# A change to a kernel

A Trainium2 kernel in Tile. Each change is traced through the code before it is run; then its result is given, and at the end why.

## The inputs

From the reference program:

~~~python
kernel_name = 'mk_adj_preln_d2_adj_512_87f22c'
def setup_inputs(seed: int = 0):
    np.random.seed(seed)
    _w = jnp.asarray
    def _rec_inputs():
        import jax
        import jax.numpy as jnp
        _gk = jax.random.key(seed)
        x = -0.0002928 + 1 * jax.random.normal(jax.random.fold_in(_gk, 1), (64, 256, 512), jnp.float32)
        _w = (1.0 + jnp.arange(256, dtype=jnp.float32)) ** -0.5
        _w = _w / _w.mean()
        _pij = jnp.clip(0.015625 * _w[:, None] * _w[None, :], 0.0, 1.0)
        _a = jax.random.uniform(jax.random.fold_in(_gk, 2), (64, 256, 256)) < _pij
        adj = _a
        return x, adj
    x, adj = _rec_inputs()
    def _L0_gnn_setup():
        import jax, jax.numpy as jnp
        import numpy as np
        QUERY_DIM = 512
        HEADS = 4
        DIM_HEAD = 64
        INNER = HEADS * DIM_HEAD
        B, N = (4, 2048)
        key = jax.random.key(seed)
        ks = jax.random.split(key, 6)
        s = 1.0 / np.sqrt(QUERY_DIM)
        x = jax.random.normal(ks[0], (B, N, QUERY_DIM), dtype=jnp.float32)
        adjacency_mask = jax.random.randint(ks[1], (B, N, N), 0, 2) > 0
        Wq = jax.random.normal(ks[2], (QUERY_DIM, INNER), dtype=jnp.float32) * s
        Wk = jax.random.normal(ks[3], (QUERY_DIM, INNER), dtype=jnp.float32) * s
        Wv = jax.random.normal(ks[4], (QUERY_DIM, INNER), dtype=jnp.float32) * s
        Wo = jax.random.normal(ks[5], (INNER, QUERY_DIM), dtype=jnp.float32) * (1.0 / np.sqrt(INNER))
        bo = jnp.zeros((QUERY_DIM,), dtype=jnp.float32)
        return {'x': x, 'adjacency_mask': adjacency_mask, 'Wq': Wq, 'Wk': Wk, 'Wv': Wv, 'Wo': Wo, 'bo': bo}
    _L0_gnn_all = _L0_gnn_setup()
    _L0_gnn_in = {k: v for k, v in _L0_gnn_all.items() if k in ('Wq', 'Wk', 'Wv', 'Wo', 'bo', )}
    del _L0_gnn_all
    def _L1_gnn_setup():
        import jax, jax.numpy as jnp
        import numpy as np
        EMB = 512
        HEADS = 8
        HEAD_DIM = 64
        INNER = HEADS * HEAD_DIM
        B, S = (2, 2048)
        SCALE = HEAD_DIM ** (-0.5)
        MIN_SCORE = -1000000000.0
        LN_EPS = 1e-05
        key = jax.random.key(seed)
        ks = jax.random.split(key, 6)
        x = jax.random.normal(ks[0], (B, S, EMB), dtype=jnp.float32)
        graph_mask = jax.random.uniform(ks[1], (B, S, S)) < 0.05
        gamma = jnp.ones((EMB,), jnp.float32)
        beta = jnp.zeros((EMB,), jnp.float32)
        w_qkv = jax.random.normal(ks[2], (3 * INNER, EMB), jnp.float32) * EMB ** (-0.5)
        w_out = jax.random.normal(ks[3], (EMB, INNER), jnp.float32) * INNER ** (-0.5)
        b_out = jnp.zeros((EMB,), jnp.float32)
        return {'x': x, 'graph_mask': graph_mask, 'gamma': gamma, 'beta': beta, 'w_qkv': w_qkv, 'w_out': w_out, 'b_out': b_out}
    _L1_gnn_all = _L1_gnn_setup()
    _L1_gnn_in = {k: v for k, v in _L1_gnn_all.items() if k in ('gamma', 'beta', 'w_qkv', 'w_out', 'b_out', )}
    del _L1_gnn_all
    return {
        "x": x,
        "adj": adj,
        "L0_gnn_Wq": _L0_gnn_in["Wq"],
        "L0_gnn_Wk": _L0_gnn_in["Wk"],
        "L0_gnn_Wv": _L0_gnn_in["Wv"],
        "L0_gnn_Wo": _L0_gnn_in["Wo"],
        "L0_gnn_bo": _L0_gnn_in["bo"],
        "L1_gnn_gamma": _L1_gnn_in["gamma"],
        "L1_gnn_beta": _L1_gnn_in["beta"],
        "L1_gnn_w_qkv": _L1_gnn_in["w_qkv"],
        "L1_gnn_w_out": _L1_gnn_in["w_out"],
        "L1_gnn_b_out": _L1_gnn_in["b_out"],
    }
~~~

## The kernel

This version passes the check below. Parts that the changes do not touch are left out, as marked.

~~~python
from contextlib import ExitStack
import concourse.bass as bass
import concourse.tile as tile
from concourse import mybir
from concourse.masks import make_identity
from concourse._compat import with_exitstack
FP = mybir.dt.float32
BF = mybir.dt.bfloat16
U8 = mybir.dt.uint8
I32 = mybir.dt.int32
AF = mybir.ActivationFunctionType
ALU = mybir.AluOpType
EPS = 1e-5
BIG = 1e30
SMAX = 3e38
LIMIT = 1e20
@with_exitstack
def general_path(
    ctx: ExitStack,
    tc: tile.TileContext,
    x: bass.AP,
    adj: bass.AP,
# ... lines 23 to 33 left out
):
    nc = tc.nc
    P = 128
    B, N, D = x.shape
    DH = 64
    G = 2
    NIC = N // P
    NT = G * NIC
    T = G * N
    NC = D // P
    I0 = wq.shape[1]
    I1 = w_out.shape[1]
    PR0, PR1 = I0 // P, I1 // P
    SCALE = DH ** -0.5
    const = ctx.enter_context(tc.tile_pool(name="gconst", bufs=1))
    io = ctx.enter_context(tc.tile_pool(name="gio", bufs=1))
    act = ctx.enter_context(tc.tile_pool(name="gact", bufs=1))
    sm = ctx.enter_context(tc.tile_pool(name="gsm", bufs=2))
    stat = ctx.enter_context(tc.tile_pool(name="gstat", bufs=2))
    ps_sc = ctx.enter_context(tc.tile_pool(name="gps_sc", bufs=3, space=bass.MemoryType.PSUM))
    ps_pt = ctx.enter_context(tc.tile_pool(name="gps_pt", bufs=2, space=bass.MemoryType.PSUM))
    ps_mm = ctx.enter_context(tc.tile_pool(name="gps_mm", bufs=3, space=bass.MemoryType.PSUM))
    ident = const.tile([P, P], FP, name="ident")
    make_identity(nc, ident)
    offdiag = const.tile([P, NIC, N], FP, name="offdiag")
# ... lines 59 to 63 left out
    mhalf = const.tile([P, NT], FP, name="mhalf")
    nc.gpsimd.memset(mhalf, -0.5)
    wqkv0 = const.tile([P, NC, 3, I0], FP, name="wqkv0")
    for k, w in enumerate((wq, wk, wv)):
        nc.scalar.dma_start(wqkv0[:, :, k, :], w.rearrange("(c p) o -> p c o", p=P))
    wo0 = const.tile([P, PR0, D], FP, name="wo0")
    nc.scalar.dma_start(wo0, wo.rearrange("(c p) o -> p c o", p=P))
    def row(v, name):
        t = const.tile([P, D], FP, name=name)
        nc.scalar.dma_start(t, bass.AP(tensor=v.tensor, offset=v.offset, ap=[[0, P], [1, D]]))
        return t
    bo_b = row(bo, "bo_b")
    bout_b = row(b_out, "bout_b")
    gb = const.tile([P, 2, NC], FP, name="gb")
    wqkv1 = const.tile([P, NC, 3 * I1], FP, name="wqkv1")
    wo1 = const.tile([P, PR1, D], FP, name="wo1")
    def late_weights():
        gbr = const.tile([2 * NC, P], FP, name="gbr")
        nc.scalar.dma_start(gbr[:NC], gamma.rearrange("(c p) -> c p", p=P))
        nc.scalar.dma_start(gbr[NC:], beta.rearrange("(c p) -> c p", p=P))
        pg = ps_mm.tile([P, 2, NC], FP, name="mm")
        nc.tensor.transpose(pg.rearrange("p a c -> p (a c)"), gbr, ident[:2 * NC, :2 * NC])
        nc.vector.tensor_copy(gb, pg)
        for src, dst in ((w_qkv, wqkv1), (w_out, wo1)):
            rows, nin = src.shape[0] // P, src.shape[1] // P
            for r0 in range(0, rows, 4):
                wr = act.tile([P, 4, src.shape[1]], FP, name="wr", tag=("h1", "oT1")[r0 // 4 % 2])
                nc.scalar.dma_start(wr, src[r0 * P:(r0 + 4) * P].rearrange("(r p) i -> p r i", p=P))
                for c in range(nin):
                    pw = ps_mm.tile([P, 4 * P], FP, name="mm")
# ... lines 94 to 98 left out
    def moments(src, name):
        mv = stat.tile([P, NT, 2], FP, name=name)
        for t in range(NT):
            bs = stat.tile([P, 6], FP, name="bs")
            nc.vector.bn_stats(bs, src[:, t, :])
            nc.vector.bn_aggr(mv[:, t, :], bs)
        return mv
    def rsqrt(var, name):
        r = stat.tile([P, NT], FP, name=name)
        nc.gpsimd.tensor_tensor(r, var, mhalf, ALU.pow)
        return r
    def center_scale(dst, src, mv, r):
        for t in range(NT):
            nc.vector.tensor_scalar(
                dst[:, t, :], src[:, t, :], mv[:, t, 0:1], r[:, t:t + 1],
                op0=ALU.subtract, op1=ALU.mult,
            )
    def transposed(h, name, evacuate):
        hT = act.tile([P, NC, T], FP, name=name)
        for c in range(NC):
            ph = ps_mm.tile([P, T], FP, name="mm")
            for t in range(NT):
                nc.tensor.transpose(ph[:, t * P:(t + 1) * P], h[:, t, c * P:(c + 1) * P], ident)
            evacuate(hT[:, c, :], ph, c)
        return hT
    def project(hT, w, inner, lyr):
        pairs = inner // P
        qT = act.tile([P, pairs, T], FP, name=f"qT{lyr}")
        kT = act.tile([P, pairs, T], FP, name=f"kT{lyr}")
        v = act.tile([P, NT, inner], FP, name=f"v{lyr}")
        for pr in range(pairs):
            for k, dst in ((0, qT), (1, kT)):
                pp = ps_mm.tile([P, T], FP, name="mm")
# ... lines 132 to 137 left out
        for t in range(NT):
            pv = ps_mm.tile([P, T], FP, name="mm")
# ... lines 140 to 146 left out
    def probs(qT, kT, neg, g, pr):
        sc = [ps_sc.tile([P, NIC, N], FP, name="sc") for _ in range(2)]
# ... lines 149 to 156 left out
        pm = sm.tile([P, 2, NIC, N], FP, name="pm")
        st = stat.tile([P, 3, 2, NIC], FP, name="st")
# ... lines 159 to 176 left out
    def weigh(pm, v, oT, g, pr):
        pT = sm.tile([P, 2, NIC, N], FP, name="pT")
        for e in range(2):
            pp = ps_pt.tile([P, NIC, N], FP, name="pt")
# ... lines 181 to 186 left out
        po = ps_mm.tile([P, T], FP, name="mm")
# ... lines 188 to 195 left out
    def attend(qkv, neg, pairs, lyr):
        qT, kT, v = qkv
        oT = act.tile([P, pairs, T], FP, name=f"oT{lyr}")
# ... lines 199 to 208 left out
    def combine(oT, w, pairs, res):
        for t in range(NT):
            po = ps_mm.tile([P, T], FP, name="mm")
            for pr in range(pairs):
                nc.tensor.matmul(
                    po[:, :D], oT[:, pr, t * P:(t + 1) * P], w[:, pr, :],
                    start=(pr == 0), stop=(pr == pairs - 1),
                )
            nc.vector.tensor_tensor(res[:, t, :], po[:, :D], res[:, t, :], ALU.add)
    def prepare(xt, ad):
        n0 = io.tile([P, NT, N], FP, name="n0")
        nc.gpsimd.tensor_scalar(n0, ad, -1.0, BIG, op0=ALU.add, op1=ALU.mult)
        n1 = io.tile([P, NT, N], FP, name="n1")
# ... lines 222 to 226 left out
        ve = stat.tile([P, NT], FP, name="ve0")
        nc.vector.tensor_scalar(ve, mv[:, :, 1], EPS, None, op0=ALU.add)
        h = act.tile([P, NT, D], FP, name="h0")
# ... lines 230 to 232 left out
        hT = transposed(
            h, "hT0", lambda d, p, c: nc.scalar.activation(d, p, AF.Relu)
        )
        qkv = project(hT, lambda c, k: wqkv0[:, c, k, :], I0, 0)
        return n0, n1, qkv
    def layer1_front(x1):
        mv = moments(x1, "mv1")
        ge = act.tile([P, NT, D], FP, name="h1")
# ... lines 241 to 245 left out
        ve = stat.tile([P, NT], FP, name="ve1")
# ... lines 247 to 252 left out
    def layer1_project(ge):
        hT = transposed(
            ge, "hT1",
            lambda d, p, c: nc.vector.tensor_scalar(
                d, p, gb[:, 0, c:c + 1], gb[:, 1, c:c + 1], op0=ALU.mult, op1=ALU.add
            ),
        )
        return project(hT, lambda c, k: wqkv1[:, c, k * I1:(k + 1) * I1], I1, 1)
    late_weights()
    with tc.For_i(0, B, G) as first:
        graphs = bass.ds(first, G)
        xt = io.tile([P, NT, D], FP, name="xt")
        nc.sync.dma_start(xt, x[graphs].rearrange("g (t p) d -> p (g t) d", p=P))
        ad = io.tile([P, NT, N], U8, name="ad")
        nc.sync.dma_start(ad, adj[graphs].rearrange("g (t p) j -> p (g t) j", p=P))
        n0, n1, qkv0 = prepare(xt, ad)
        oT0 = attend(qkv0, n0, PR0, 0)
        combine(oT0, wo0, PR0, xt)
        qkv1 = layer1_project(layer1_front(xt))
        oT1 = attend(qkv1, n1, PR1, 1)
# ... lines 273 to 293 left out
):
    nc = tc.nc
    P = 128
    B, N, D = x.shape
    DH = 64
    G = 2
    NSTEP = B // G
    NIC = N // P
    NT = G * NIC
    T = G * N
    NC = D // P
    I0 = wq.shape[1]
    I1 = w_out.shape[1]
    PR0, PR1 = I0 // P, I1 // P
    SCALE = DH ** -0.5
    const = ctx.enter_context(tc.tile_pool(name="const", bufs=1))
    io = ctx.enter_context(tc.tile_pool(name="io", bufs=2))
    act = ctx.enter_context(tc.tile_pool(name="act", bufs=1))
    sm = ctx.enter_context(tc.tile_pool(name="sm", bufs=2))
    stat = ctx.enter_context(tc.tile_pool(name="stat", bufs=4))
    dram = ctx.enter_context(tc.tile_pool(name="dram", bufs=2, space=bass.MemoryType.DRAM))
    ps_sc = ctx.enter_context(tc.tile_pool(name="ps_sc", bufs=4, space=bass.MemoryType.PSUM))
    ps_mm = ctx.enter_context(tc.tile_pool(name="ps_mm", bufs=1, space=bass.MemoryType.PSUM))
    ctx.enter_context(tc.manual_schedule(engines={mybir.EngineType.PE, mybir.EngineType.DVE, mybir.EngineType.Activation, mybir.EngineType.Pool}))
    banks, held = ["m0", "m1", "m2", "m3"], set()
    def mm_tile(shape, dt=FP, hold=False):
        tag = next(b for b in banks if b not in held)
        banks.remove(tag)
        banks.append(tag)
        if hold:
            held.add(tag)
        return ps_mm.tile(shape, dt, name="mm", tag=tag)
    identb = const.tile([P, P], BF, name="identb")
    nc.vector.tensor_copy(identb, ident)
    offdiag = const.tile([P, G, P], BF, name="offdiag")
    for g in range(G):
        nc.vector.tensor_scalar(offdiag[:, g, :], ident, -1.0, 1.0, op0=ALU.mult, op1=ALU.add)
    ones = const.tile([P, 32], FP, name="ones")
    nc.vector.memset(ones, 1.0)
    mhalf = const.tile([P, NT], FP, name="mhalf")
    nc.gpsimd.memset(mhalf, -0.5)
    NB = 7
    A_OF = {(0, 0): 0, (0, 1): 1, (1, 0): 2, (1, 1): 3}
    B_OF = ((0, 8, 7), (1, 3, 1))
    PRODUCT = {1: (0, 0), 2: (1, 1), 3: (6, 2), 4: (3, 6), 5: (2, 3), 6: (4, 4), 7: (5, 5)}
    def weight_sum(eng, w, i):
        n, a, b, op = (
            (5, 0, 2, ALU.subtract), (2, 2, 3, ALU.add), (4, 2, 0, ALU.subtract), (6, 1, 4, ALU.subtract),
        )[i]
        eng.tensor_tensor(w[:, n], w[:, a], w[:, b], op)
    def act_sums0(b, eng=nc.gpsimd):
        eng.tensor_tensor(b[:, 3], b[:, 7], b[:, 0], ALU.subtract)
    def act_sums1(b, eng=nc.gpsimd):
        eng.tensor_tensor(b[:, 4], b[:, 2], b[:, 3], ALU.subtract)
        eng.tensor_tensor(b[:, 5], b[:, 2], b[:, 7], ALU.subtract)
        eng.tensor_tensor(b[:, 6], b[:, 1], b[:, 4], ALU.subtract)
    H0, H1, HD = I0 // 2, I1 // 2, D // 2
    HC, HP1 = NC // 2, PR1 // 2
    wqk0 = const.tile([P, NB, HC, 2, H0], FP, name="wqk0")
    wv0 = const.tile([P, NC, I0], FP, name="wv0")
    wo0 = const.tile([P, PR0, D], FP, name="wo0")
    wqkv1 = const.tile([P, NB, HC, 3, H1], FP, name="wqkv1")
    wo1 = const.tile([P, NB, HP1, HD], FP, name="wo1")
    bo_b = const.tile([P, D], FP, name="bo_b")
    bout_b = const.tile([P, D], FP, name="bout_b")
    gb = const.tile([P, 2, NC], FP, name="gb")
    def first_weights():
        for i in range(2):
            for k, w in enumerate((wq, wk)):
                nc.sync.dma_start(
                    wqk0[:, 2 * i:2 * i + 2, :, k, :].rearrange("p j c o -> p (j c) o"),
                    w[:, i * H0:(i + 1) * H0].rearrange("(c p) o -> p c o", p=P),
                )
        nc.scalar.dma_start(wv0, wv.rearrange("(c p) o -> p c o", p=P))
        nc.scalar.dma_start(wo0, wo.rearrange("(c p) o -> p c o", p=P))
        for v, t in ((bo, bo_b), (b_out, bout_b)):
            nc.scalar.dma_start(t, bass.AP(tensor=v.tensor, offset=v.offset, ap=[[0, P], [1, D]]))
        gbr = sm.tile([2 * NC, P], FP, name="gbr", tag="inv", bufs=1)
        nc.scalar.dma_start(gbr[:NC], gamma.rearrange("(c p) -> c p", p=P))
        nc.scalar.dma_start(gbr[NC:], beta.rearrange("(c p) -> c p", p=P))
        return gbr
    def gamma_beta(gbr):
        pg = mm_tile([P, 2, NC])
        nc.tensor.transpose(pg.rearrange("p a c -> p (a c)"), gbr, ident[:2 * NC, :2 * NC])
        nc.vector.tensor_copy(gb, pg)
    def weight_loads():
        pair = act.tile([P, 2, 4, D], FP, name="wr", tag="oT1")
        blocks = [
            pair[:, 0], pair[:, 1],
            act.tile([P, 4, D], FP, name="wr", tag="v1"), io.tile([P, 4, D], FP, name="wr", tag="xt"),
        ]
        for n, wr in enumerate(blocks):
            src, r0 = (w_qkv, 4 * n) if n < 3 else (w_out, 0)
            nc.scalar.dma_start(wr, src[r0 * P:(r0 + 4) * P].rearrange("(r p) i -> p r i", p=P))
        return blocks
    def weight_block(wr, n, c):
        pw = mm_tile([P, 4 * P])
        for r in range(4):
            nc.tensor.transpose(pw[:, r * P:(r + 1) * P], wr[:, r, c * P:(c + 1) * P], ident)
        for i in range(2):
            blk = A_OF[i, c // HC]
            dst = wqkv1[:, blk, c % HC, n, :] if n < 3 else wo1[:, blk, c % HC, :]
            copy = nc.vector.tensor_copy if i == 0 and c % 2 == 0 else nc.scalar.copy
            copy(dst, pw[:, i * H1:(i + 1) * H1])
    S = [dict() for _ in range(NSTEP)]
    def load_h(s):
        h = act.tile([P, NT, D], FP, name="h")
        src = x[s * G:(s + 1) * G].rearrange("g (t p) d -> p (g t) d", p=P)
        if s == 0:
            for t in range(NT):
                nc.sync.dma_start(h[:, t, :], src[:, t, :])
        else:
            nc.sync.dma_start(h, src)
        ad = io.tile([P, NT, N], U8, name="ad", bufs=1)
        nc.sync.dma_start(ad, adj[s * G:(s + 1) * G].rearrange("g (t p) j -> p (g t) j", p=P))
        S[s].update(h=h, ad=ad)
    def load_x(s):
        xt = io.tile([P, NT, D], FP, name="xt")
        nc.sync.dma_start(xt, x[s * G:(s + 1) * G].rearrange("g (t p) d -> p (g t) d", p=P))
        S[s]["xt"] = xt
    def first_bias(s):
        xt = S[s]["xt"]
        for t in range(NT):
            nc.gpsimd.tensor_tensor(xt[:, t, :], xt[:, t, :], bo_b, ALU.add)
    def adjacency_cast(s):
        S[s]["adb"] = act.tile([P, NT, N], BF, name="adb", tag="ab")
        nc.gpsimd.tensor_copy(S[s]["adb"], S[s]["ad"])
    def neighbours(s, g):
        st = S[s]
        if g == 0:
            st["any"] = stat.tile([P, NT], FP, name="any_of", bufs=2)
        rows = slice(g * NIC, (g + 1) * NIC)
        nc.vector.tensor_reduce(
            st["any"][:, rows], st["ad"][:, rows], axis=mybir.AxisListType.X, op=ALU.max
        )
    def spread_neighbours(s):
        row = dram.tile([NT, P], FP, name="row")
        nc.sync.dma_start(row.rearrange("t p -> p t"), S[s]["any"])
        ne = S[s]["ne"] = act.tile([P, T], FP, name="ne")
        nc.sync.dma_start(ne, bass.AP(tensor=row.tensor, offset=row.offset, ap=[[0, P], [1, T]]))
    def adjacency_turn(s):
        adb = S[s]["adb"]
        pa = mm_tile([P, NIC, G, N], BF)
        for g in range(G):
            for kc in range(NIC):
                for ic in range(NIC):
                    nc.tensor.transpose(
                        pa[:, kc, g, ic * P:(ic + 1) * P],
                        adb[:, g * NIC + ic, kc * P:(kc + 1) * P], identb,
                    )
        S[s]["adT"] = act.tile([P, NIC, G, N], BF, name="adT", tag="ab")
        nc.scalar.copy(S[s]["adT"], pa)
    def masks(s):
        st = S[s]
        adT = st["adT"]
        n1 = st["n1"] = act.tile([P, NIC, G, N], BF, name="n1", bufs=3)
        n0 = st["n0"] = act.tile([P, NIC, G, N], BF, name="n0")
        nc.gpsimd.tensor_scalar(n1, adT, -1.0, BIG, op0=ALU.add, op1=ALU.mult)
        for kc in range(NIC):
            nc.gpsimd.tensor_tensor(
                n0[:, kc].rearrange("p g n -> p (g n)"),
                n1[:, kc].rearrange("p g n -> p (g n)"), st["ne"], ALU.mult,
            )
        for kc in range(NIC):
            v = n1[:, kc, :, kc * P:(kc + 1) * P]
            nc.gpsimd.tensor_tensor(v, v, offdiag, ALU.mult)
    def moments(mv, src, t):
        bs = stat.tile([P, 6], FP, name="bs")
        nc.vector.bn_stats(bs, src[:, t, :])
        nc.vector.bn_aggr(mv[:, t, 0:2], bs)
    def row_scales(s, var):
        st = S[s]
        st["r"] = stat.tile([P, NT], FP, name="r", bufs=3)
        st["mr"] = stat.tile([P, NT], FP, name="mr", bufs=3)
        nc.gpsimd.tensor_tensor(st["r"], var, mhalf, ALU.pow)
        nc.gpsimd.tensor_scalar(
            st["mr"], st["mean"][:, :, 0], -1.0, 0.0, op0=ALU.mult, op1=ALU.add
        )
        nc.gpsimd.tensor_tensor(st["mr"], st["mr"], st["r"], ALU.mult)
    def scale_row(s, t):
        h, r, mr = S[s]["h"], S[s]["r"][:, t:t + 1], S[s]["mr"][:, t:t + 1]
        if s == 0 and t % 2:
            nc.vector.tensor_scalar(h[:, t, :], h[:, t, :], r, mr, op0=ALU.mult, op1=ALU.add)
        else:
            nc.scalar.activation(h[:, t, :], h[:, t, :], AF.Identity, bias=mr, scale=r)
    def norm0(s, t):
        st = S[s]
        if t == 0:
            st["mean"] = stat.tile([P, NT, 2], FP, name="mv0", bufs=2)
        moments(st["mean"], st["h"], t)
        if t == NT - 1:
            ve = stat.tile([P, NT], FP, name="ve0", bufs=2)
            nc.gpsimd.tensor_scalar(
                ve, st["mean"][:, :, 1], EPS, 1.0, op0=ALU.add, op1=ALU.mult
            )
            row_scales(s, ve)
    def norm1(s, t):
        st, x1 = S[s], S[s]["xt"]
        if t == 0:
            st["mv"] = stat.tile([P, NT, 3], FP, name="mv1", bufs=2)
            st["mean"] = stat.tile([P, NT, 2], FP, name="mg", bufs=2)
            st["h"] = act.tile([P, NT, D], FP, name="h")
        mv, h = st["mv"], st["h"]
        moments(mv, x1, t)
        nc.scalar.mul(mv[:, t, 2:3], mv[:, t, 0:1], -1.0)
        nc.scalar.activation(h[:, t, :], x1[:, t, :], AF.Relu, bias=mv[:, t, 2:3])
    def second_bias(s, t):
        x1 = S[s]["xt"]
        nc.gpsimd.tensor_tensor(x1[:, t, :], x1[:, t, :], bout_b, ALU.add)
    def norm1_rest(s, t):
        st = S[s]
        mv, mg, h = st["mv"], st["mean"], st["h"]
        moments(mg, h, t)
        if t == NT - 1:
            ve = stat.tile([P, NT], FP, name="ve1", bufs=2)
            nc.gpsimd.tensor_scalar(ve, mv[:, :, 1], EPS, EPS, op0=ALU.add, op1=ALU.mult)
            nc.gpsimd.tensor_tensor(ve, ve, mg[:, :, 1], ALU.add)
            row_scales(s, ve)
    def transpose_h(s, lyr, c):
        st = S[s]
        if c == 0:
            st["hT"] = act.tile([P, NB + 1, HC, N], FP, name="hT")
        ph = mm_tile([P, G, N])
        pv = ph.rearrange("p g n -> p (g n)")
        for t in range(NT):
            nc.tensor.transpose(pv[:, t * P:(t + 1) * P], st["h"][:, t, c * P:(c + 1) * P], ident)
        b0, b1, step = B_OF[c // HC]
        dst = st["hT"][:, b0:b1:step, c % HC, :]
        if lyr == 0:
            nc.scalar.activation(dst, ph, AF.Relu)
        else:
            nc.scalar.activation(
                dst, ph, AF.Identity, bias=gb[:, 1, c:c + 1], scale=gb[:, 0, c:c + 1]
            )
    def evacuate(n, bank, region):
        r11, r12, r21, r22 = region
        add = nc.vector.tensor_tensor
        if n == 1:
            nc.scalar.copy(r21, bank)
        elif n == 6:
            add(r21, bank, r21, ALU.add)
        elif n == 5:
            add(r22, bank, r21, ALU.add)
        elif n == 7:
            add(r22, bank, r22, ALU.add)
        elif n == 2:
            nc.scalar.copy(r11, bank)
        elif n == 3:
            add(r12, bank, r21, ALU.add)
        else:
            add(r21, bank, r21, ALU.add)
    def accumulate(n, bank, region, u, last):
        r11, r12, r21, r22 = region
        add = nc.vector.tensor_tensor
        if n == 1:
            nc.scalar.copy(u, bank)
        elif n == 6:
            add(u, bank, u, ALU.add)
        elif n in (5, 7):
            add(r22, bank, r22, ALU.add)
        elif n == 2:
            add(r11, bank, r11, ALU.add)
        elif n == 4:
            add(r21, bank, r21, ALU.add)
        else:
            add(r12, bank, r12, ALU.add)
        sums = SUM_U_LAST if last else SUM_U
        if n in sums:
            r = region[sums[n]]
            (nc.vector if last else nc.gpsimd).tensor_tensor(r, r, u, ALU.add)
    SUM_U = {7: 3, 3: 1, 4: 2}
    SUM_U_LAST = {6: 1, 7: 3, 4: 2}
    SHARED = {2: 1, 4: 7, 3: 5}
    def bank_of(st, key, n, width):
        if n not in SHARED:
            hold = n in SHARED.values()
            bank = mm_tile([P, 2, width], hold=hold)
            if hold:
                st[key, n] = bank, banks[-1]
            return bank, True
        bank, tag = st.pop((key, SHARED[n]))
        held.remove(tag)
        banks.remove(tag)
        banks.append(tag)
        return bank, False
    def project_qk(s, lyr, a, n):
        st = S[s]
        half, w = (PR0, PR1)[lyr] // 2, (wqk0, wqkv1)[lyr]
        if n == 1:
            for pr in (a, a + half):
                st["qk", lyr, pr] = sm.tile([P, 2, T], FP, name="qk", bufs=3)
        t0, t1 = st["qk", lyr, a], st["qk", lyr, a + half]
        bank, first = bank_of(st, ("qk", a), n, N)
        wa, ba = PRODUCT[n]
        for k in range(2):
            for c in range(HC):
                nc.tensor.matmul(
                    bank[:, k, :], w[:, wa, c, k, a * P:(a + 1) * P], st["hT"][:, ba, c, :],
                    start=first and (k, c) == (0, 0), stop=(k, c) == (1, HC - 1),
                    skip_group_check=True,
                )
        def rest():
            evacuate(n, bank, (t0[:, :, :N], t0[:, :, N:], t1[:, :, :N], t1[:, :, N:]))
            if lyr == 0 and n in (3, 4):
                t = t0 if n == 3 else t1
                nc.gpsimd.tensor_tensor(t[:, 0, :], t[:, 0, :], st["ne"], ALU.mult)
        return rest
    def token_rows(out_tile, width):
        return [
            out_tile[:, j * NIC:(j + 1) * NIC, i * width:(i + 1) * width]
            for i in range(2) for j in range(2)
        ]
    def project_v0(s, t):
        st = S[s]
        if t == 0:
            st["v0"] = act.tile([P, NT, I0], FP, name="v0")
        bank = mm_tile([P, I0])
        for c in range(NC):
# ... lines 612 to 616 left out
            )
        return lambda: nc.scalar.copy(st["v0"][:, t, :], bank)
    def project_v1(s, n):
        st = S[s]
        if n == 1:
            st["v1"] = act.tile([P, NT, I1], FP, name="v1")
        bank, first = bank_of(st, "v", n, H1)
        wa, ba = PRODUCT[n]
        for t in range(NIC):
            for c in range(HC):
                nc.tensor.matmul(
                    bank[:, t, :], st["hT"][:, ba, c, t * P:(t + 1) * P], wqkv1[:, wa, c, 2, :],
                    start=first and (t, c) == (0, 0), stop=(t, c) == (NIC - 1, HC - 1),
                    skip_group_check=True,
                )
        return lambda: evacuate(n, bank, token_rows(st["v1"], H1))
    def combine0(s, t):
        st = S[s]
        bank = mm_tile([P, D])
        for pr in range(PR0):
            nc.tensor.matmul(
                bank, st["oT0"][:, pr, t // NIC, t % NIC * P:(t % NIC + 1) * P], wo0[:, pr, :],
                start=(pr == 0), stop=(pr == PR0 - 1),
            )
        return lambda: nc.vector.tensor_tensor(st["xt"][:, t, :], bank, st["xt"][:, t, :], ALU.add)
    def combine1(s, n):
        st = S[s]
        if n == 1:
            st["u"] = sm.tile([P, NIC, HD], FP, name="u", bufs=1)
        bank, first = bank_of(st, "c", n, HD)
        wa, ba = PRODUCT[n]
        for t in range(NIC):
            for c in range(HP1):
                nc.tensor.matmul(
                    bank[:, t, :], st["oT1"][:, ba, c, t * P:(t + 1) * P], wo1[:, wa, c, :],
                    start=first and (t, c) == (0, 0), stop=(t, c) == (NIC - 1, HP1 - 1),
                    skip_group_check=True,
                )
        return lambda: accumulate(n, bank, token_rows(st["xt"], HD), st["u"], s == NSTEP - 1)
    def store_block(s, i, j):
        rows, cols = slice(j * NIC, (j + 1) * NIC), slice(i * HD, (i + 1) * HD)
        nc.sync.dma_start(
            out[s * G + j, :, cols].rearrange("(t p) d -> p t d", p=P), S[s]["xt"][:, rows, cols]
        )
    def store(s):
        nc.sync.dma_start(
            out[s * G:(s + 1) * G].rearrange("g (t p) d -> p (g t) d", p=P), S[s]["xt"]
        )
    units = [0]
    def scores(s, lyr, pr):
        st = S[s]
        qk = st.pop(("qk", lyr, pr))
        sc = [[ps_sc.tile([P, NIC, N], FP, name="sc") for e in range(2)] for g in range(G)]
        for g in range(G):
# ... lines 671 to 678 left out
        p = [sm.tile([P, G, NIC, N], FP, name="p", bufs=4) for _ in range(2)]
        pd = sm.tile([P, 2, G, N], FP, name="pd", bufs=1)
        st["sc", lyr, pr], st["p", lyr, pr] = sc, (p, pd)
    def mask_scores(s, lyr, pr, g):
        st = S[s]
        sc, (p, pd), neg = st["sc", lyr, pr][g], st["p", lyr, pr], st[f"n{lyr}"]
        for e in range(2):
            nc.vector.tensor_tensor(p[e][:, g], sc[e], neg[:, :, g, :], ALU.add)
    def exponentials(s, lyr, pr, g):
        p, pd = S[s]["p", lyr, pr]
        for e in range(2):
            nc.scalar.activation(p[e][:, g], p[e][:, g], AF.Exp, scale=SCALE)
    def engine_of(s, lyr, pr):
        return nc.vector if (s, lyr) == (NSTEP - 1, 1) and pr in (1, 3) else nc.gpsimd
    def key_halves(s, lyr, pr, e):
        p, pd = S[s]["p", lyr, pr]
        engine_of(s, lyr, pr).tensor_tensor(pd[:, e], p[e][:, :, 0, :], p[e][:, :, 1, :], ALU.add)
    def weigh(s, lyr, pr, first):
        st = S[s]
        p, pd = st.pop(("p", lyr, pr))
        po = ps_sc.tile([P, G, N], FP, name="sc")
        for g in range(G):
            for kc in range(NIC):
                for r0 in range(0, P, 32):
                    nc.tensor.matmul(
                        po[r0:r0 + 32, g, :],
                        st[f"v{lyr}"][:, g * NIC + kc, pr * P + r0:pr * P + r0 + 32],
                        p[r0 // DH][:, g, kc, :], start=(kc == 0), stop=(kc == NIC - 1),
                    )
        if lyr == 0:
            if first:
                st["oT0"] = act.tile([P, PR0, G, N], FP, name="oT0")
            dst = st["oT0"][:, pr]
        else:
            if first:
                st["oT1"] = act.tile([P, NB + 1, HP1, N], FP, name="oT1")
            b0, b1, step = B_OF[pr // HP1]
            dst = st["oT1"][:, b0:b1:step, pr % HP1, :]
        nc.scalar.copy(dst, po)
        sums = mm_tile([P, N])
        for g in range(G):
            for e in range(2):
                r0 = 32 * (2 * g + e)
                nc.tensor.matmul(
                    sums[r0:r0 + 32, :], ones, pd[:, e, g, :], start=True, stop=True
                )
        st["dst", lyr, pr] = dst, sums
    def invert(s, lyr, pr):
        st = S[s]
        dst, sums = st["dst", lyr, pr]
        inv = sm.tile([P, N], FP, name="inv", bufs=1)
        for i in range(2):
# ... lines 731 to 736 left out
        invb = sm.tile([P, G, N], FP, name="invb", bufs=1)
        for g in range(G):
            for e in range(2):
                r0 = 32 * (2 * g + e)
                for d0 in range(e * DH, (e + 1) * DH, 32):
                    queue = nc.scalar if d0 % DH and (s, lyr, pr) == (NSTEP - 1, 1, 3) else nc.sync
                    queue.dma_start(invb[d0:d0 + 32, g, :], inv[r0:r0 + 32, :])
        st["dst", lyr, pr] = dst, invb
    def normalise(s, lyr, pr):
        dst, invb = S[s].pop(("dst", lyr, pr))
        engine_of(s, lyr, pr).tensor_tensor(dst, dst, invb, ALU.mult)
    PERIOD = 6.13
    LAST = 0.001
    events = []
    def at(period, place, fn, *args):
        events.append((period * PERIOD + place, len(events), fn, args))
    def at_dense(period, place, length, fn, *args):
        rest = []
        at(period, place, lambda: rest.append(fn(*args)))
        at(period, place + length - LAST, lambda: rest[0]())
    def at_set(period, place, order, fn, *args):
        for i, n in enumerate(order):
            at_dense(period, place + i / 7, 1 / 7, fn, *args, n)
    SET = (1, 6, 5, 2, 7, 3, 4)
    SETC = (1, 5, 2, 6, 7, 3, 4)
    def visit(period, w, prev, cur):
        w -= 0.0003
        if 0 <= prev[0] < NSTEP:
            at(period, w, weigh, *prev)
            last = prev[:2] == (NSTEP - 1, 1)
            at(period, w + (0.05 if last and prev[2] in (1, 3) else 0), invert, *prev[:3])
            at(period, w + (0.63 if prev[1:3] == (1, 1) else 0.55), normalise, *prev[:3])
        if 0 <= cur[0] < NSTEP:
            at(period, w, scores, *cur)
            at(period, w, mask_scores, *cur, 0)
            at(period, w + 0.05, exponentials, *cur, 0)
            at(period, w + 1 / 7, mask_scores, *cur, 1)
            at(period, w + 0.18, exponentials, *cur, 1)
            at(period, w + 0.2, key_halves, *cur, 0)
            at(period, w + 0.3, key_halves, *cur, 1)
    AT_C0, AT_Q0, AT_V0, AT_H1, AT_C1 = 3.0, 3.57, 4.57, 5.13, 5.131
    for s in range(-1, NSTEP):
        p = s
        if s >= 0:
            visit(p, 0.0, (s + 1, 0, 0, True), (s + 1, 0, 1))
            visit(p, 1.0, (s + 1, 0, 1, False), (s, 1, 0))
        visit(p, 2.0, (s, 1, 0, True), (s, 1, 2))
        visit(p, 3.0, (s, 1, 2, False), (s, 1, 1))
        visit(p, AT_Q0 + 2 / 7, (s, 1, 1, False), (s, 1, 3))
        if s >= 0:
            visit(p, AT_V0, (s, 1, 3, False), (s + 2, 0, 0))
    visit(-2, AT_V0, (-1, 0, 0, True), (0, 0, 0))
    visit(-2, AT_H1, (0, 0, 0, True), (0, 0, 1))
    visit(-2, AT_H1 + 0.67, (0, 0, 1, False), (-1, 0, 0))
    visit(-1, 2.3, (-1, 0, 0, False), (1, 0, 0))
    for s in range(NSTEP):
        p = s - 2
        if s == 1:
            p -= 3.93 / PERIOD
        at(p - 1 if s != 1 else -2, 5.7 if s != 1 else 3.2, load_h, s)
        at(p, (2.9, 2.4)[s] if s < 2 else 0.2, adjacency_cast, s)
        for t in range(NT):
            at(p, 0.5 + 0.4 * t if s != 1 else 1.8 + 0.2 * t, norm0, s, t)
            at(p, 2.3 + 0.1 * t if s != 1 else 2.6 + 0.1 * t, scale_row, s, t)
        for g in range(G):
            at(p, (1.8, 2.7)[s] if s < 2 else 0.58 + 0.14 * g, neighbours, s, g)
        at(p, (1.81, 2.71)[s] if s < 2 else 0.75, spread_neighbours, s)
        at(p, (3.146, 3.584)[s] if s < 2 else 2.2, adjacency_turn, s)
        at(p, (3.3, 3.727)[s] if s < 2 else 2.75, masks, s)
        for c in range(NC):
            at(p, AT_C0 + 0.14 * (c // 2) + 0.001 * c, transpose_h, s, 0, c)
        at(p, AT_C0 + 0.1, lambda s=s: act_sums0(S[s]["hT"]))
        at(p, AT_C0 + 0.2, lambda s=s: act_sums1(S[s]["hT"]))
        at_set(p, AT_Q0 if s != 1 else 3.3, SET, project_qk, s, 0, 0)
        for t in range(NT):
            at_dense(p, AT_V0 + 0.14 * t, 0.14, project_v0, s, t)
        p = s - 1
        if s == 0:
            p -= 2.23 / PERIOD
        at(p, 1.0 if s else 0.0, load_x, s)
        at(p, 1.8 if s else 0.8, first_bias, s)
        for t in range(NT):
            at_dense(p, AT_C0 + 0.01 + 0.14 * t, 0.14, combine0, s, t)
            at(p, AT_C0 + 0.3 + 0.14 * t, norm1, s, t)
            at(p, (3.55, 3.7, 4.05, 4.2)[t], norm1_rest, s, t)
            at(p, 3.62 + 0.08 * t, second_bias, s, t)
            at(p, 4.5 + 0.1 * t, scale_row, s, t)
        for c in range(NC):
            at(p, AT_H1 + 0.0001 * c, transpose_h, s, 1, c)
        at(p, AT_C1 + 0.15, lambda s=s: act_sums0(S[s]["hT"]))
        at(p, AT_C1 + 0.5, lambda s=s: act_sums1(S[s]["hT"]))
        p = s
        at_set(p, 0.0, SET, project_qk, s, 1, 0)
        at_set(p, 1.0, SET, project_v1, s)
        at_set(p, 2.0, SET, project_qk, s, 1, 1)
        at(p, 4.55, lambda s=s: act_sums0(S[s]["oT1"], engine_of(s, 1, 1)))
        if s < NSTEP - 1:
            at(p, AT_C1 + 0.1, lambda s=s: act_sums1(S[s]["oT1"]))
            at_set(p, AT_C1, SETC, combine1, s)
            at(p, 6.3, store, s)
        else:
            at(p, AT_C1 + 0.4, lambda s=s: act_sums1(S[s]["oT1"], nc.vector))
            at_set(p, AT_C1, (1, 5, 2, 3, 6, 7, 4), combine1, s)
            for n, (i, j) in enumerate(((0, 0), (0, 1), (1, 1), (1, 0))):
                at(p, AT_C1 + (3, 6, 6, 7)[n] / 7, store_block, s, i, j)
    gbr, blocks = [], []
    at(-3, 5.71, lambda: gbr.append(first_weights()))
    for i in range(4):
        at(-2, 2.75, weight_sum, nc.vector, wqk0, i)
    at(-2, 3.5, lambda: blocks.extend(weight_loads()))
    at(-2, AT_V0 + 0.2, lambda: gamma_beta(gbr[0]))
    for i in range(16):
        place = 3.3 - 3.93 + 1 / 7 - 0.0005 if i < 4 else 0.2 + 0.07 * i if i < 8 else 1.34 + 0.1 * (i - 8)
        at(-1, place, lambda i=i: weight_block(blocks[i // 4], i // 4, i % 4))
    for i in range(4):
        at(-1, 0.1 + 0.01 * i, weight_sum, nc.vector, wqkv1[:, :, :, 0, :], i)
        at(-1, 1.0 + 0.01 * i, weight_sum, nc.vector, wqkv1[:, :, :, 1, :], i)
        at(0, 0.2 + i / 7, weight_sum, nc.vector, wqkv1[:, :, :, 2, :], i)
        at(0, 1.3 + 0.5 * i, weight_sum, nc.gpsimd, wo1, i)
    for _, _, fn, args in sorted(events, key=lambda e: e[:2]):
        fn(*args)
def kernel_body(tc, *args):
    nc = tc.nc
    B, N, _ = args[0].shape
    P = 128
    with tc.tile_pool(name="guard", bufs=1) as guard:
        extremes = guard.tile([P, B // 2 * 6], FP, name="extremes")
        ident = guard.tile([P, P], FP, name="ident")
        make_identity(nc, ident)
        fast_path(tc, *args, ident, extremes)
        safe = guard.tile([1, 1], I32, name="safe")
        with tc.tile_pool(name="gps", bufs=1, space=bass.MemoryType.PSUM) as ps:
            top = guard.tile([P, 1], FP, name="top")
            nc.vector.tensor_reduce(top, extremes, axis=mybir.AxisListType.X, op=ALU.max)
            row = ps.tile([1, P], FP, name="row")
            nc.tensor.transpose(row, top, ident)
            all_top = guard.tile([1, 1], FP, name="all_top")
# ... lines 874 to 878 left out
_INS = ['x', 'adj', 'L0_gnn_Wq', 'L0_gnn_Wk', 'L0_gnn_Wv', 'L0_gnn_Wo', 'L0_gnn_bo',
        'L1_gnn_gamma', 'L1_gnn_beta', 'L1_gnn_w_qkv', 'L1_gnn_w_out', 'L1_gnn_b_out']
_OUTS = [((64, 256, 512), 'float32')]
def kernel(**inputs):
# ... lines 883 to 889 left out
    for name in _INS:
        a = _np.ascontiguousarray(inputs[name])
        arrays[f"in_{name}_dram"] = a
        args.append(nc.dram_tensor(f"in_{name}_dram", a.shape, _mybir.dt.from_np(a.dtype), kind="ExternalInput").ap())
    for i, (shape, dtype) in enumerate(_OUTS):
        dt = _mybir.dt.from_np(_np.dtype(dtype))
        args.append(nc.dram_tensor(f"out_{i}_dram", shape, dt, kind="ExternalOutput").ap())
# ... lines 897 to 902 left out
~~~

## The check

Each version is built for the chip and then run in the instruction-level simulator with its race detector on. The run must end, and the outputs must be finite and agree with the reference within bounds. A version can fail by a data race, a semaphore race, a deadlock, NaN or inf, wrong values, a read of memory that it has not written, or a refusal by the build. The simulator fills memory that was never written with NaN and refuses most reads of bytes that still belong to an earlier tile. Tile gives a tile its slot at its first write; tiles of one tag take their slots in the order in which the code first writes them, while other ready work may be reordered; a deadlock over slots is found when the kernel is built.

## Change 1, to the kernel above

~~~diff
--- before.py
+++ after.py
@@ -335,6 +335,7 @@
     NB = 7
     A_OF = {(0, 0): 0, (0, 1): 1, (1, 0): 2, (1, 1): 3}
     B_OF = ((0, 8, 7), (1, 3, 1))
+    O_OF = ((0, 6, 5), (1, 3, 1))
     PRODUCT = {1: (0, 0), 2: (1, 1), 3: (6, 2), 4: (3, 6), 5: (2, 3), 6: (4, 4), 7: (5, 5)}
     def weight_sum(eng, w, i):
         n, a, b, op = (
@@ -342,16 +343,16 @@
         )[i]
         eng.tensor_tensor(w[:, n], w[:, a], w[:, b], op)
     def act_sums0(b, eng=nc.gpsimd):
-        eng.tensor_tensor(b[:, 3], b[:, 7], b[:, 0], ALU.subtract)
+        eng.tensor_tensor(b[:, 3], b[:, 7 if b.shape[1] > NB else 5], b[:, 0], ALU.subtract)
     def act_sums1(b, eng=nc.gpsimd):
         eng.tensor_tensor(b[:, 4], b[:, 2], b[:, 3], ALU.subtract)
-        eng.tensor_tensor(b[:, 5], b[:, 2], b[:, 7], ALU.subtract)
+        eng.tensor_tensor(b[:, 5], b[:, 2], b[:, 7 if b.shape[1] > NB else 5], ALU.subtract)
         eng.tensor_tensor(b[:, 6], b[:, 1], b[:, 4], ALU.subtract)
     H0, H1, HD = I0 // 2, I1 // 2, D // 2
-    HC, HP1 = NC // 2, PR1 // 2
+    HC, HP0, HP1 = NC // 2, PR0 // 2, PR1 // 2
     wqk0 = const.tile([P, NB, HC, 2, H0], FP, name="wqk0")
     wv0 = const.tile([P, NC, I0], FP, name="wv0")
-    wo0 = const.tile([P, PR0, D], FP, name="wo0")
+    wo0 = const.tile([P, NB, HP0, HD], FP, name="wo0")
     wqkv1 = const.tile([P, NB, HC, 3, H1], FP, name="wqkv1")
     wo1 = const.tile([P, NB, HP1, HD], FP, name="wo1")
     bo_b = const.tile([P, D], FP, name="bo_b")
@@ -365,7 +366,11 @@
                     w[:, i * H0:(i + 1) * H0].rearrange("(c p) o -> p c o", p=P),
                 )
         nc.scalar.dma_start(wv0, wv.rearrange("(c p) o -> p c o", p=P))
-        nc.scalar.dma_start(wo0, wo.rearrange("(c p) o -> p c o", p=P))
+        for i in range(2):
+            nc.scalar.dma_start(
+                wo0[:, 2 * i:2 * i + 2].rearrange("p j c o -> p (j c) o"),
+                wo[:, i * HD:(i + 1) * HD].rearrange("(c p) o -> p c o", p=P),
+            )
         for v, t in ((bo, bo_b), (b_out, bout_b)):
             nc.scalar.dma_start(t, bass.AP(tensor=v.tensor, offset=v.offset, ap=[[0, P], [1, D]]))
         gbr = sm.tile([2 * NC, P], FP, name="gbr", tag="inv", bufs=1)
@@ -421,15 +426,15 @@
     def neighbours(s, g):
         st = S[s]
         if g == 0:
-            st["any"] = stat.tile([P, NT], FP, name="any_of", bufs=2)
+            st["any"] = stat.tile([P, NT], BF, name="any_of", bufs=2)
         rows = slice(g * NIC, (g + 1) * NIC)
         nc.vector.tensor_reduce(
             st["any"][:, rows], st["ad"][:, rows], axis=mybir.AxisListType.X, op=ALU.max
         )
     def spread_neighbours(s):
-        row = dram.tile([NT, P], FP, name="row")
+        row = dram.tile([NT, P], BF, name="row")
         nc.sync.dma_start(row.rearrange("t p -> p t"), S[s]["any"])
-        ne = S[s]["ne"] = act.tile([P, T], FP, name="ne")
+        ne = S[s]["ne"] = act.tile([P, T], BF, name="ne")
         nc.sync.dma_start(ne, bass.AP(tensor=row.tensor, offset=row.offset, ap=[[0, P], [1, T]]))
     def adjacency_turn(s):
         adb = S[s]["adb"]
@@ -458,13 +463,13 @@
             v = n1[:, kc, :, kc * P:(kc + 1) * P]
             nc.gpsimd.tensor_tensor(v, v, offdiag, ALU.mult)
     def moments(mv, src, t):
-        bs = stat.tile([P, 6], FP, name="bs")
+        bs = stat.tile([P, 6], FP, name="bs", bufs=2)
         nc.vector.bn_stats(bs, src[:, t, :])
         nc.vector.bn_aggr(mv[:, t, 0:2], bs)
     def row_scales(s, var):
         st = S[s]
-        st["r"] = stat.tile([P, NT], FP, name="r", bufs=3)
-        st["mr"] = stat.tile([P, NT], FP, name="mr", bufs=3)
+        st["r"] = stat.tile([P, NT], FP, name="r", bufs=2)
+        st["mr"] = stat.tile([P, NT], FP, name="mr", bufs=2)
         nc.gpsimd.tensor_tensor(st["r"], var, mhalf, ALU.pow)
         nc.gpsimd.tensor_scalar(
             st["mr"], st["mean"][:, :, 0], -1.0, 0.0, op0=ALU.mult, op1=ALU.add
@@ -482,14 +487,15 @@
             st["mean"] = stat.tile([P, NT, 2], FP, name="mv0", bufs=2)
         moments(st["mean"], st["h"], t)
         if t == NT - 1:
-            ve = stat.tile([P, NT], FP, name="ve0", bufs=2)
+            ve = stat.tile([P, NT], FP, name="ve", bufs=2)
             nc.gpsimd.tensor_scalar(
                 ve, st["mean"][:, :, 1], EPS, 1.0, op0=ALU.add, op1=ALU.mult
             )
             row_scales(s, ve)
-    def norm1(s, t):
-        st, x1 = S[s], S[s]["xt"]
-        if t == 0:
+    NORM1 = (2, 3, 0, 1)
+    def norm1(s, k):
+        st, x1, t = S[s], S[s]["xt"], NORM1[k]
+        if k == 0:
             st["mv"] = stat.tile([P, NT, 3], FP, name="mv1", bufs=2)
             st["mean"] = stat.tile([P, NT, 2], FP, name="mg", bufs=2)
             st["h"] = act.tile([P, NT, D], FP, name="h")
@@ -500,12 +506,12 @@
     def second_bias(s, t):
         x1 = S[s]["xt"]
         nc.gpsimd.tensor_tensor(x1[:, t, :], x1[:, t, :], bout_b, ALU.add)
-    def norm1_rest(s, t):
-        st = S[s]
+    def norm1_rest(s, k):
+        st, t = S[s], NORM1[k]
         mv, mg, h = st["mv"], st["mean"], st["h"]
         moments(mg, h, t)
-        if t == NT - 1:
-            ve = stat.tile([P, NT], FP, name="ve1", bufs=2)
+        if k == NT - 1:
+            ve = stat.tile([P, NT], FP, name="ve", bufs=2)
             nc.gpsimd.tensor_scalar(ve, mv[:, :, 1], EPS, EPS, op0=ALU.add, op1=ALU.mult)
             nc.gpsimd.tensor_tensor(ve, ve, mg[:, :, 1], ALU.add)
             row_scales(s, ve)
@@ -581,7 +587,7 @@
         half, w = (PR0, PR1)[lyr] // 2, (wqk0, wqkv1)[lyr]
         if n == 1:
             for pr in (a, a + half):
-                st["qk", lyr, pr] = sm.tile([P, 2, T], FP, name="qk", bufs=3)
+                st["qk", lyr, pr] = sm.tile([P, 2, T], FP, name="qk", bufs=2)
         t0, t1 = st["qk", lyr, a], st["qk", lyr, a + half]
         bank, first = bank_of(st, ("qk", a), n, N)
         wa, ba = PRODUCT[n]
@@ -630,29 +636,22 @@
                     skip_group_check=True,
                 )
         return lambda: evacuate(n, bank, token_rows(st["v1"], H1))
-    def combine0(s, t):
-        st = S[s]
-        bank = mm_tile([P, D])
-        for pr in range(PR0):
-            nc.tensor.matmul(
-                bank, st["oT0"][:, pr, t // NIC, t % NIC * P:(t % NIC + 1) * P], wo0[:, pr, :],
-                start=(pr == 0), stop=(pr == PR0 - 1),
-            )
-        return lambda: nc.vector.tensor_tensor(st["xt"][:, t, :], bank, st["xt"][:, t, :], ALU.add)
-    def combine1(s, n):
+    def combine(s, lyr, n):
         st = S[s]
         if n == 1:
             st["u"] = sm.tile([P, NIC, HD], FP, name="u", bufs=1)
+        oT, w, half = st[f"oT{lyr}"], (wo0, wo1)[lyr], (HP0, HP1)[lyr]
         bank, first = bank_of(st, "c", n, HD)
         wa, ba = PRODUCT[n]
         for t in range(NIC):
-            for c in range(HP1):
+            for c in range(half):
                 nc.tensor.matmul(
-                    bank[:, t, :], st["oT1"][:, ba, c, t * P:(t + 1) * P], wo1[:, wa, c, :],
-                    start=first and (t, c) == (0, 0), stop=(t, c) == (NIC - 1, HP1 - 1),
+                    bank[:, t, :], oT[:, ba, c, t * P:(t + 1) * P], w[:, wa, c, :],
+                    start=first and (t, c) == (0, 0), stop=(t, c) == (NIC - 1, half - 1),
                     skip_group_check=True,
                 )
-        return lambda: accumulate(n, bank, token_rows(st["xt"], HD), st["u"], s == NSTEP - 1)
+        last = (s, lyr) == (NSTEP - 1, 1)
+        return lambda: accumulate(n, bank, token_rows(st["xt"], HD), st["u"], last)
     def store_block(s, i, j):
         rows, cols = slice(j * NIC, (j + 1) * NIC), slice(i * HD, (i + 1) * HD)
         nc.sync.dma_start(
@@ -707,13 +706,12 @@
                     )
         if lyr == 0:
             if first:
-                st["oT0"] = act.tile([P, PR0, G, N], FP, name="oT0")
-            dst = st["oT0"][:, pr]
-        else:
-            if first:
-                st["oT1"] = act.tile([P, NB + 1, HP1, N], FP, name="oT1")
-            b0, b1, step = B_OF[pr // HP1]
-            dst = st["oT1"][:, b0:b1:step, pr % HP1, :]
+                st["oT0"] = act.tile([P, NB, HP0, N], FP, name="oT0")
+        elif first:
+            st["oT1"] = act.tile([P, NB, HP1, N], FP, name="oT1")
+        half = (HP0, HP1)[lyr]
+        b0, b1, step = O_OF[pr // half]
+        dst = st[f"oT{lyr}"][:, b0:b1:step, pr % half, :]
         nc.scalar.copy(dst, po)
         sums = mm_tile([P, N])
         for g in range(G):
@@ -745,7 +743,7 @@
     def normalise(s, lyr, pr):
         dst, invb = S[s].pop(("dst", lyr, pr))
         engine_of(s, lyr, pr).tensor_tensor(dst, dst, invb, ALU.mult)
-    PERIOD = 6.13
+    PERIOD = 6.2
     LAST = 0.001
     events = []
     def at(period, place, fn, *args):
@@ -759,6 +757,7 @@
             at_dense(period, place + i / 7, 1 / 7, fn, *args, n)
     SET = (1, 6, 5, 2, 7, 3, 4)
     SETC = (1, 5, 2, 6, 7, 3, 4)
+    SETC0 = (1, 6, 5, 2, 7, 3, 4)
     def visit(period, w, prev, cur):
         w -= 0.0003
         if 0 <= prev[0] < NSTEP:
@@ -774,7 +773,10 @@
             at(period, w + 0.18, exponentials, *cur, 1)
             at(period, w + 0.2, key_halves, *cur, 0)
             at(period, w + 0.3, key_halves, *cur, 1)
-    AT_C0, AT_Q0, AT_V0, AT_H1, AT_C1 = 3.0, 3.57, 4.57, 5.13, 5.131
+            if cur[1:] == (0, 1):
+                at(period + 1, 1.75, lambda: act_sums0(S[cur[0]]["oT0"]))
+                at(period + 1, 1.76, lambda: act_sums1(S[cur[0]]["oT0"]))
+    AT_C0, AT_Q0, AT_V0, AT_H1, AT_C1 = 3.0, 3.64, 4.64, 5.2, 5.201
     for s in range(-1, NSTEP):
         p = s
         if s >= 0:
@@ -782,7 +784,7 @@
             visit(p, 1.0, (s + 1, 0, 1, False), (s, 1, 0))
         visit(p, 2.0, (s, 1, 0, True), (s, 1, 2))
         visit(p, 3.0, (s, 1, 2, False), (s, 1, 1))
-        visit(p, AT_Q0 + 2 / 7, (s, 1, 1, False), (s, 1, 3))
+        visit(p, AT_Q0, (s, 1, 1, False), (s, 1, 3))
         if s >= 0:
             visit(p, AT_V0, (s, 1, 3, False), (s + 2, 0, 0))
     visit(-2, AT_V0, (-1, 0, 0, True), (0, 0, 0))
@@ -804,9 +806,9 @@
         at(p, (3.146, 3.584)[s] if s < 2 else 2.2, adjacency_turn, s)
         at(p, (3.3, 3.727)[s] if s < 2 else 2.75, masks, s)
         for c in range(NC):
-            at(p, AT_C0 + 0.14 * (c // 2) + 0.001 * c, transpose_h, s, 0, c)
+            at(p, AT_C0 + 0.001 * c, transpose_h, s, 0, c)
         at(p, AT_C0 + 0.1, lambda s=s: act_sums0(S[s]["hT"]))
-        at(p, AT_C0 + 0.2, lambda s=s: act_sums1(S[s]["hT"]))
+        at(p, AT_C0 + (0.2 if s < 2 else 0.35), lambda s=s: act_sums1(S[s]["hT"]))
         at_set(p, AT_Q0 if s != 1 else 3.3, SET, project_qk, s, 0, 0)
         for t in range(NT):
             at_dense(p, AT_V0 + 0.14 * t, 0.14, project_v0, s, t)
@@ -815,12 +817,13 @@
             p -= 2.23 / PERIOD
         at(p, 1.0 if s else 0.0, load_x, s)
         at(p, 1.8 if s else 0.8, first_bias, s)
-        for t in range(NT):
-            at_dense(p, AT_C0 + 0.01 + 0.14 * t, 0.14, combine0, s, t)
-            at(p, AT_C0 + 0.3 + 0.14 * t, norm1, s, t)
-            at(p, (3.55, 3.7, 4.05, 4.2)[t], norm1_rest, s, t)
-            at(p, 3.62 + 0.08 * t, second_bias, s, t)
-            at(p, 4.5 + 0.1 * t, scale_row, s, t)
+        for i, n in enumerate(SETC0):
+            at_dense(p, AT_C0 + 0.14 + i / 14, 1 / 14, combine, s, 0, n)
+        for t in range(NT):
+            at(p, (3.8, 3.82, 3.94, 3.96)[t], norm1, s, t)
+            at(p, (4.08, 4.1, 4.22, 4.24)[t], norm1_rest, s, t)
+            at(p, 4.0 + 0.08 * t, second_bias, s, t)
+            at(p, 4.6 + 0.1 * t, scale_row, s, t)
         for c in range(NC):
             at(p, AT_H1 + 0.0001 * c, transpose_h, s, 1, c)
         at(p, AT_C1 + 0.15, lambda s=s: act_sums0(S[s]["hT"]))
@@ -832,17 +835,18 @@
         at(p, 4.55, lambda s=s: act_sums0(S[s]["oT1"], engine_of(s, 1, 1)))
         if s < NSTEP - 1:
             at(p, AT_C1 + 0.1, lambda s=s: act_sums1(S[s]["oT1"]))
-            at_set(p, AT_C1, SETC, combine1, s)
+            at_set(p, AT_C1, SETC, combine, s, 1)
             at(p, 6.3, store, s)
         else:
             at(p, AT_C1 + 0.4, lambda s=s: act_sums1(S[s]["oT1"], nc.vector))
-            at_set(p, AT_C1, (1, 5, 2, 3, 6, 7, 4), combine1, s)
+            at_set(p, AT_C1, (1, 5, 2, 3, 6, 7, 4), combine, s, 1)
             for n, (i, j) in enumerate(((0, 0), (0, 1), (1, 1), (1, 0))):
                 at(p, AT_C1 + (3, 6, 6, 7)[n] / 7, store_block, s, i, j)
     gbr, blocks = [], []
     at(-3, 5.71, lambda: gbr.append(first_weights()))
     for i in range(4):
         at(-2, 2.75, weight_sum, nc.vector, wqk0, i)
+        at(-2, AT_V0, weight_sum, nc.vector, wo0, i)
     at(-2, 3.5, lambda: blocks.extend(weight_loads()))
     at(-2, AT_V0 + 0.2, lambda: gamma_beta(gbr[0]))
     for i in range(16):
~~~

### Trace

1. Hunks in order.
- `O_OF` is added, and `act_sums0`/`act_sums1` pick block 5 in place of 7 when `b.shape[1]` is 7.
- `wo0` becomes seven blocks, `[P, NB, HP0, HD]`, with two loads into blocks 0:2 and 2:4.
- `any_of`, `row`, `ne` become BF.
- `bs`, `r`, `mr` get two slots. `ve0` and `ve1` share tag `ve`.
- `norm1`/`norm1_rest` visit rows in the order `NORM1 = (2, 3, 0, 1)`.
- `qk` goes from three slots to two.
- `combine0` and `combine1` merge into `combine`. Key "c", tile `u` and the held banks now serve both layers.
- `oT0` and `oT1` both have seven blocks, in pool `act`, bufs=1.
- `PERIOD` is 6.2 and the places `AT_*` move. `visit` adds two Pool events for `oT0`. Layer 0 combine, norm1 and scale places move. `weight_sum` on `wo0` is added.

2. Block arithmetic. `0:6:5` gives blocks 0 and 5; `1:3:1` gives 1 and 2. `act_sums0` writes b3 = b5 - b0. `act_sums1` writes b4 = b2 - b3, then b5 = b2 - b5 in place, then b6 = b1 - b4. The old value of b5 has its last reader in that in-place line, and product 7 reads the new one through `7: (5, 5)`. With PR0 = 256/128 = 2, HP0 = 1: pr 0 fills 0 and 5, pr 1 fills 1 and 2. With PR1 = 4, HP1 = 2: pr 0, 1 fill 0 and 5, pr 2, 3 fill 1 and 2. Consistent.

3. `wo0` weights: `wo` columns i*256 onward, two 128-row chunks, land in blocks 2i and 2i+1, as `A_OF` wants. `weight_sum` on `wo0` runs at -12.4 + 4.64 = -7.76. Its four calls write blocks 5, 2, 4, 6 in the same recipe as `wqk0`. The first combine comes at -5.29, so weights precede it.

4. Are two `qk` slots enough? Layer 1 set a=0 at period s, 0.0 writes from about 0.14; its pairs 0 and 2 are read by `scores` at 0.9997 and 1.9997. Set a=1 writes from 2.14 and is read at 2.9997 and 3.6397. The layer 0 set starts at 3.64 and writes from 3.78, read at 4.6397 and 6.1997. The next set writes from 6.34. In the prologue, the s=0 set ends at -7.76; its scores are at -7.7603 and -7.2003. The s=1 set begins at 3.3 - 6.2 - 3.93 = -6.83. No third tile is live; the move of the visit to `AT_Q0` closes this.

5. BF for `any_of` holds a maximum of 0 or 1, exact. Both DMA ends are BF, so no cast is asked of the SP queue. `ne` as an input beside an FP `t[:, 0, :]` on Pool is elementwise with an fp32 interior. Exact values result.

6. Layer 1 sums in steady state. `weigh` of (s,1,1) is at 3.6397 and its `normalise` at +0.63 = 4.27, before `act_sums0` at 4.55. Pair 3: 4.6397 + 0.55 = 5.19, before `act_sums1` at 5.301. Product 5, second in `SETC`, needs b3 only, and 6 is fourth. In the last step `act_sums1` is at 5.601 and product 6 at 5.201 + 4/7 = 5.772. Ordered.

7. Layer 0 sums. The new lines are `if cur[1:] == (0, 1): at(period + 1, 1.75, lambda: act_sums0(S[cur[0]]["oT0"]))` and the 1.76 one. Is this before the combine of the same s? For graph step k >= 1, cur = (k,0,1) comes from `visit(p, 0.0, (s + 1, 0, 0, True), (s + 1, 0, 1))` with p = k-1. The sums are thus placed at period k, 1.75, that is 6.2k + 1.75. `combine, s, 0, n` uses `p = s - 1`, first at 6.2(k-1) + 3.14 = 6.2k - 3.06. The sums come 4.81 after it.

8. The prologue: cur = (0,0,1) is visited with period -2 at `AT_H1`, so the sums are at -6.2 + 1.75 = -4.45. Combine for s=0 has base -6.2 - 2.23 = -8.43 and starts at -5.29. `SETC0` takes 1, then 6, then 5: product 6 reads block 4 at about -5.22 and product 5 reads block 3 at about -5.15, products 7 and 4 read 5 and 6 by -4.8. All precede -4.45. Nothing else writes blocks 3, 4 or 6 of `oT0`: `scalar.copy(dst, po)` and `normalise` touch only 0, 5, 1, 2. So PE would read memory with no writer before it.

9. What does the lateness do to the slot? `st["oT0"]` has tag `oT0` with bufs=1. For k=1 the tile is first written by the copy in `weigh(1,0,0,True)` at -0.0003, and its last accessors are the Pool sums at 6.2 + 1.75 = 7.95 and 7.96. The tile for k=2 is first written by the copy in `weigh(2,0,0,True)` at 6.1997. That write needs the k=1 tile released, and the release depends on all its accessors, the Pool sums at 7.95 included.

10. Can Pool reach 7.95 first? `manual_schedule` names PE, DVE, Activation and Pool, so Pool keeps event order. `normalise(2,0,0)` is at 6.1997 + 0.55 = 6.75, on `nc.gpsimd` by `engine_of`, and it reads `dst`, the k=2 tile. It stands ahead of the sums. The chain is: copy into tile 2 waits for the release of tile 1, which waits for the sums on Pool, which stand behind `normalise(2,0,0)`, which waits for that copy. This is a cycle. For k=0 there is none: the sums at -4.45 precede the k=1 copy at -0.0003. It repeats for every k from 1 to NSTEP-2 = 30.

11. Remaining places. Held banks: the half-step combine at 3.14 to 3.64 follows the set ending at 3.0 and precedes the one at 3.64, so two sets do not overlap there. `u` of layer 0 is last read near 3.64, and the layer 1 `u` begins at 5.2. `NORM1` allocates on k == 0 and finishes on k == NT-1, with all four rows covered. `r` and `mr` with two slots: the layer 1 pair is written near 4.24, after the layer 0 `scale_row` at 2.3 to 2.6 has read its own. None of these adds a fault.

12. Interior lines of `weigh` and `invert` partly left out do not bear on the cycle, which rests on the printed copy and `normalise`.

13. Forecast. Two faults come from the same `period + 1`: blocks read before any write (step 8), met only in simulation, and a slot cycle on `oT0` (step 10), certain under the fixed Pool order and met when the kernel is built. The cycle comes first. The alternative, should the build let it through, is the unwritten read in product 6 of step 0.

Verdict before the run: it deadlocks (chance of passing: 4 in 100).

### Result

The version deadlocked.

~~~text
DeadlockException: Deadlock detected!
Tile ad_2444 (needed by I-2445, InstDMACopy from kernel.py::413) is waiting for a slot of tag 'ad' (without tag= or offset=, a tile's tag is its name) of pool 'io' (bufs=1); all of that tag's slots are held by ad_1629.
Tile oT0_1669 (needed by I-1670, InstTensorCopy from kernel.py::715) is waiting for a slot of tag 'oT0' (without tag= or offset=, a tile's tag is its name) of pool 'act' (bufs=1); all of that tag's slots are held by oT0_853.
Tile xt_2649 (needed by I-2650, InstDMACopy from kernel.py::417) is waiting for a slot of tag 'xt' (without tag= or offset=, a tile's tag is its name) of pool 'io' (bufs=2); all of that tag's slots are held by xt_1019, xt_1834.
If the tiles on a line above must be live at the same time, raise bufs= for their tag or give some of them another tag.
  line 901, in kernel: with _tile.TileContext(nc) as tc:
~~~

## Trying a fix

Steps 9 and 10 found it: I-1670, the copy that first writes `oT0_1669`, waits for `oT0_853`, whose late Pool sums stand behind `normalise`. The `ad_2444` and `xt_2649` lines follow. The sums need places after `normalise` and before `combine`, in the prologue too.

~~~diff
--- before.py
+++ after.py
@@ -775,6 +775,7 @@
             at(period, w + 0.3, key_halves, *cur, 1)
             if cur[1:] == (0, 1):
-                at(period + 1, 1.75, lambda: act_sums0(S[cur[0]]["oT0"]))
-                at(period + 1, 1.76, lambda: act_sums1(S[cur[0]]["oT0"]))
+                place = 1.75 if period >= 0 else 6.57
+                at(period, place, lambda: act_sums0(S[cur[0]]["oT0"]))
+                at(period, place + 0.01, lambda: act_sums1(S[cur[0]]["oT0"]))
     AT_C0, AT_Q0, AT_V0, AT_H1, AT_C1 = 3.0, 3.64, 4.64, 5.2, 5.201
     for s in range(-1, NSTEP):
~~~

In a steady period `normalise` of pair 1 is at 1.5497, the sums at 1.75 and 1.76, `combine` from 3.14. In the prologue these are -5.98, -5.83 and -5.82, and -5.29. Both the slot cycle and the unwritten blocks should go. The risk left is a hidden fault in the last step, whose order differs, or in the simulated values; the counts of `qk`, `u` and held banks came out clean, so this weighs little. Chance of passing: 88 in 100.

The patched version passed the check.

The run confirms that the patched schedule builds and that the outputs agree, so the sums come before the combine at both places; it was not run on a chip. It does not show the slot cycle and the unwritten blocks apart, since one edit cures both. The patch cures the fault: the sums move to where their values are needed, no slot or wait is added by hand, and every part of the change stays.

## Why change 1 failed

The rule is that a tile gives back its slot only when all its accessors are done, as Tile releases a tile, and that the next tile of the tag needs the slot at its first write; `oT0` has one slot by `bufs=1` of pool `act`. Before the change `oT0` had no sums: its last readers were the matmuls of `combine0`, placed ahead of the next first write.

On a chip. The build stops while the instructions are being ordered, so no program exists and nothing reaches a chip.

The trace in hindsight. The forecast was right. Steps 7, 9 and 10 decided it, and they hold. Step 12 is false where it says that interior lines of `weigh` are left out: the `weigh` of the fast path is printed whole, and the gaps nearest to it are in `scores` and `invert`. Step 1 is false where it says that the places `AT_*` move: `AT_C0` stays at 3.0, and only the other four move. The forecast does not rest on either. Step 10 took Pool's fixed order from the `manual_schedule` line; the result fits this but does not show it separately.

Step 8's second fault, product 6 of step 0 reading block 4 before its sums, was never met in a run, since the failing version did not build. The patched version does not have it: the sums of step 0 stand at -12.4 + 6.57 = -5.83, after `normalise(0, 0, 1)` at about -5.98 and before the combine at -5.29. Its pass also fits what steps 4 and 11 say of two slots each for `qk`, `r` and `mr`.

To carry over. When a hand-placed schedule gains an event that reads or writes a tile, compute its absolute time for one middle step and the first, and compare it with the consumer's time and with the first write of the later tile that needs its slot; with `bufs=1` that is the next tile of the tag. Check too which instructions needing that later tile stand earlier on the same queue.
